# A change to a kernel

A Trainium2 kernel in Tile for eight cores. Each change is traced through the code before it is run; then its result is given, and at the end why.

## The inputs

From the reference program:

~~~python
kernel_name = 'mk_adj_resnorm_d2_adj_256_227f5c'
def setup_float32(seed: int = 0):
    np.random.seed(seed)
    _w = jnp.asarray
    def _rec_inputs():
        import jax
        import jax.numpy as jnp
        _gk = jax.random.key(0)
        x = -0.0003929 + 0.9999 * jax.random.normal(jax.random.fold_in(_gk, 1), (8, 2048, 256), jnp.float32)
        _w = (1.0 + jnp.arange(2048, dtype=jnp.float32)) ** -0.5
        _w = _w / _w.mean()
        _pij = jnp.clip(0.00195312 * _w[:, None] * _w[None, :], 0.0, 1.0)
        _a = jax.random.uniform(jax.random.fold_in(_gk, 2), (2048, 2048)) < _pij
        _a = jnp.logical_or(_a, jnp.swapaxes(_a, -1, -2))
        _a = jnp.logical_or(_a, jnp.eye(2048, dtype=bool))
        _af = _a.astype(jnp.float32)
        _af = _af * jax.random.uniform(jax.random.fold_in(_gk, 3), (2048, 2048), jnp.float32, 0.05, 1)
        adj = _af
        return x, adj
    x, adj = _rec_inputs()
    def _L0_gnn_setup():
        import jax, jax.numpy as jnp
        import numpy as np
        EPS = 1e-05
        def _batchnorm(x, gamma, beta):
            mu = jnp.mean(x, axis=0)
            var = jnp.var(x, axis=0)
            return (x - mu) * jax.lax.rsqrt(var + EPS) * gamma + beta
        key = jax.random.key(0)
        ks = jax.random.split(key, 4)
        b, n, d, h, o = (32, 2048, 256, 512, 256)
        features = jax.random.normal(ks[0], (b, n, d), dtype=jnp.float32)
        A = jax.random.uniform(ks[1], (n, n), dtype=jnp.float32)
        lim1 = float(np.sqrt(6.0 / (d + h)))
        W1 = jax.random.uniform(ks[2], (h, d), minval=-lim1, maxval=lim1, dtype=jnp.float32)
        b1 = jnp.zeros((h,), jnp.float32)
        lim2 = float(np.sqrt(6.0 / (h + o)))
        W2 = jax.random.uniform(ks[3], (o, h), minval=-lim2, maxval=lim2, dtype=jnp.float32)
        b2 = jnp.zeros((o,), jnp.float32)
        g1 = jnp.ones((h,), jnp.float32)
        be1 = jnp.zeros((h,), jnp.float32)
        g2 = jnp.ones((o,), jnp.float32)
        be2 = jnp.zeros((o,), jnp.float32)
        return {'features': features, 'A': A, 'W1': W1, 'b1': b1, 'g1': g1, 'be1': be1, 'W2': W2, 'b2': b2, 'g2': g2, 'be2': be2}
    _L0_gnn_all = _L0_gnn_setup()
    _L0_gnn_in = {k: v for k, v in _L0_gnn_all.items() if k in ('W1', 'b1', 'g1', 'be1', 'W2', 'b2', 'g2', 'be2', )}
    del _L0_gnn_all
    def _L1_gnn_setup():
        import jax, jax.numpy as jnp
        import numpy as np
        B, N, IN_DIM, OUT_DIM, H = (2, 4096, 256, 256, 4)
        HEAD_DIM = OUT_DIM // H
        EDGE_P = 0.01
        key = jax.random.key(0)
        k1, k2, k3 = jax.random.split(key, 3)
        h = jax.random.normal(k1, (B, N, IN_DIM), dtype=jnp.float32)
        W = jax.random.normal(k2, (IN_DIM, 3 * OUT_DIM), dtype=jnp.float32) / np.sqrt(IN_DIM)
        adj = (jax.random.uniform(k3, (N, N)) < EDGE_P).astype(jnp.float32)
        adj = jnp.maximum(adj, jnp.eye(N, dtype=jnp.float32))
        return {'h': h, 'W': W, 'adj': adj}
    _L1_gnn_all = _L1_gnn_setup()
    _L1_gnn_in = {k: v for k, v in _L1_gnn_all.items() if k in ('W', )}
    del _L1_gnn_all
    return {
        "x": x,
        "adj": adj,
        "L0_gnn_W1": _L0_gnn_in["W1"],
        "L0_gnn_b1": _L0_gnn_in["b1"],
        "L0_gnn_g1": _L0_gnn_in["g1"],
        "L0_gnn_be1": _L0_gnn_in["be1"],
        "L0_gnn_W2": _L0_gnn_in["W2"],
        "L0_gnn_b2": _L0_gnn_in["b2"],
        "L0_gnn_g2": _L0_gnn_in["g2"],
        "L0_gnn_be2": _L0_gnn_in["be2"],
        "L1_gnn_W": _L1_gnn_in["W"],
    }
def setup_inputs():
    return {k: jnp.asarray(v).astype(jnp.bfloat16) for k, v in setup_float32(0).items()}
~~~

## The kernel

This version passes the check below.

~~~python
import concourse.bass as bass
from concourse import mybir
FP = mybir.dt.float32
BF = mybir.dt.bfloat16
AF = mybir.ActivationFunctionType
ALU = mybir.AluOpType
AX = mybir.AxisListType
GROUPS = [list(range(8))]
EPS = 1e-5
N = 2048
D = 256
NT = 16
def input_shard_spec():
    return {}
def bc(ap, axis, shape):
    return ap.unsqueeze(axis).to_broadcast(shape)
def after(tc, inst, other, why):
    tc.add_manual_dep(inst.ins, other.ins.name,
                      mybir.DependencyInfo(mybir.DependencyClass.Sync, mybir.DependencyReason.DATA), reason=why)
def kernel(tc, ins, outs):
    nc = tc.nc
    V, S, G, T, SY = nc.vector, nc.scalar, nc.gpsimd, nc.tensor, nc.sync
    x, adj, out = ins["x"], ins["adj"], outs[0]
    W1, W2, W = ins["L0_gnn_W1"], ins["L0_gnn_W2"], ins["L1_gnn_W"]
    cpool = tc.alloc_tile_pool(name="const", bufs=1)
    early = tc.alloc_tile_pool(name="early", bufs=1)
    S.preload_act_table_set("natural_log_exp_and_others")
    pid = SY.partition_id()
    vpid = V.partition_id()
    sh = [early.tile([128, N], BF, name=f"sh{s}") for s in range(2)]
    adjv = adj.rearrange("(p r s) m -> p r s m", r=8, s=2)
    for s in range(2):
        SY.dma_start(out=sh[s][:], in_=adjv[:, bass.ds(pid, 1), s, :].rearrange("p r m -> p (r m)"))
    xb, xlds = [], []
    for b in range(8):
        t = early.tile([128, NT, D], BF, name=f"x{b}")
        xlds.append(SY.dma_start(out=t[:], in_=x[b].rearrange("(p t) d -> p t d", t=NT)))
        xb.append(t)
        if b == 1:
            xown = cpool.tile([128, 8, 2, D], BF, name="xown")
            xv = x.rearrange("b (p r s) d -> p b r (s d)", r=8, s=2)
            lown = SY.dma_start(out=xown[:].rearrange("p b s d -> p b (s d)"),
                                in_=xv[:, :, bass.ds(pid, 1), :].rearrange("p b r f -> p b (r f)"))
            xlds.append(lown)
    for i in range(2, len(xlds)):
        after(tc, xlds[i], xlds[i - 2], "few loads in flight")
    idf = cpool.tile([128, 128], FP, name="idf")
    G.memset(idf[:], 1.0)
    G.affine_select(out=idf[:], in_=idf[:], compare_op=ALU.is_equal, fill=0.0, base=0,
                    pattern=[[-1, 128]], channel_multiplier=1)
    ones = cpool.tile([128, 128], BF, name="ones")
    V.memset(ones[:], 1.0)
    idb = cpool.tile([128, 128], BF, name="idb")
    V.tensor_copy(out=idb[:], in_=idf[:])
    epsc = cpool.tile([128, 1], FP, name="epsc")
    V.memset(epsc[:], EPS)
    onec = cpool.tile([128, 1], FP, name="onec")
    V.memset(onec[:], 1.0)
    sel = {}
    for k in (16, 8, 4):
        sel[k] = cpool.tile([8 * k, k], FP, name=f"sel{k}")
        V.tensor_reduce(out=sel[k][:], in_=idf[0:8 * k, 0:8 * k].rearrange("p (r k) -> p k r", k=k), axis=AX.X, op=ALU.add)
    w1n = early.tile([128, 4, D], BF, name="w1n")
    G.dma_start(out=w1n[:], in_=W1.rearrange("(b p) d -> p b d", p=128))
    w2n = early.tile([128, 2, 512], BF, name="w2n")
    G.dma_start(out=w2n[:], in_=W2.rearrange("(b p) h -> p b h", p=128))
    wq = cpool.tile([128, 2, 768], BF, name="wq")
    G.dma_start(out=wq[:], in_=W.rearrange("(k p) c -> p k c", p=128))
    gb1 = cpool.tile([128, 2, 4], BF, name="gb1")
    G.dma_start(out=gb1[:, 0, :], in_=ins["L0_gnn_g1"].rearrange("(b p) -> p b", p=128))
    G.dma_start(out=gb1[:, 1, :], in_=ins["L0_gnn_be1"].rearrange("(b p) -> p b", p=128))
    gb2 = cpool.tile([128, 2, 2], BF, name="gb2")
    G.dma_start(out=gb2[:, 0, :], in_=ins["L0_gnn_g2"].rearrange("(b p) -> p b", p=128))
    G.dma_start(out=gb2[:, 1, :], in_=ins["L0_gnn_be2"].rearrange("(b p) -> p b", p=128))
    mask = cpool.tile([128, NT, 256], BF, name="mask")
    ATs = early.tile([128, NT, 256], BF, name="ATs")
    w1t = early.tile([128, 2, 512], BF, name="w1t")
    w2t = early.tile([128, 4, D], BF, name="w2t")
    st1 = cpool.tile([128, 4, 4, 6], FP, name="st1")
    st2 = cpool.tile([128, 2, 4, 6], FP, name="st2")
    ps1 = tc.alloc_tile_pool(name="ps1", bufs=1, space=bass.MemoryType.PSUM)
    def gather_sum(pl, k, name):
        pt = ps1.tile([k, 128], FP, name=f"{name}_pt", tag="misc", bufs=2)
        T.transpose(pt[:], pl, idf[:])
        mine = cpool.tile([k, 128], FP, name=f"{name}_mine")
        V.tensor_copy(out=mine[:], in_=pt[:])
        every = cpool.tile([8 * k, 128], FP, name=f"{name}_every")
        with tc.collective(replica_groups=GROUPS, shared_outs=[every[:]], sems=1) as cc:
            (recv,) = cc.sems
            inc = cc.remote_dma_broadcast_einops(every[:], mine[:], remote_sem=recv, repeat="R p f -> S (R p) f")
            trig = cc.last_trigger
            cc.wait_inc(recv, inc, acquire=[every[:]])
        tot = ps1.tile([128, k], FP, name=f"{name}_tot", tag="misc", bufs=2)
        T.matmul(tot[:], lhsT=every[:], rhs=sel[k][:], start=True, stop=True)
        return tot, trig
    shv = [sh[s][:].rearrange("q (p t) -> q t p", t=NT) for s in range(2)]
    rs = cpool.tile([128, 2], FP, name="rs")
    S.activation(ATs[:, 0:8, :].rearrange("p a b -> p (a b)"), sh[0][:], AF.Copy, accum_out=rs[:, 0:1])
    V.tensor_reduce(out=rs[:, 1:2], in_=sh[1][:], axis=AX.X, op=ALU.add)
    dg = cpool.tile([128, 2, 128], FP, name="dg")
    for s in range(2):
        V.tensor_tensor(out=dg[:, s, :],
                        in0=sh[s][:].rearrange("q (p r u) -> q u r p", r=8, u=2)[:, s, bass.ds(vpid, 1), :].rearrange("q r p -> q (r p)"),
                        in1=idf[:], op=ALU.mult)
    dsum = cpool.tile([128, 2], FP, name="dsum")
    V.tensor_reduce(out=dsum[:], in_=dg[:], axis=AX.X, op=ALU.add)
    V.tensor_tensor(out=rs[:], in0=rs[:], in1=dsum[:], op=ALU.subtract)
    cs = ps1.tile([128, 16], FP, name="cs", tag="misc", bufs=2)
    for t in range(NT):
        for s in range(2):
            T.matmul(cs[:, t:t + 1], lhsT=shv[s][:, t, :], rhs=ones[:, 0:1], start=(s == 0), stop=(s == 1))
    pl0 = cpool.tile([128, 16], FP, name="pl0")
    V.tensor_copy(out=pl0[:], in_=cs[:])
    V.tensor_tensor(out=pl0[:, bass.ds(vpid * 2, 2)], in0=pl0[:, bass.ds(vpid * 2, 2)], in1=rs[:], op=ALU.add)
    deg, trig = gather_sum(pl0[:], 16, "deg")
    for ld in xlds[2:4]:
        after(tc, ld, trig, "the exchange goes ahead of the bulk loads")
    dinv = cpool.tile([128, 16], FP, name="dinv")
    S.activation(dinv[:], deg[:], AF.Ln, bias=onec[:])
    S.activation(dinv[:], dinv[:], AF.Exp, scale=-0.5)
    for q in range(4):
        p = ps1.tile([128, 4, 256], BF, name="trp", tag="tr", bufs=2)
        for i in range(4):
            for s in range(2):
                T.transpose(p[:, i, s * 128:(s + 1) * 128], shv[s][:, 4 * q + i, :], idb[:])
        (V.tensor_copy if q % 2 == 0 else S.copy)(out=mask[:, 4 * q:4 * q + 4, :], in_=p[:])
    for b in range(4):
        p = ps1.tile([128, 2, 128], BF, name="wtp", tag="tr", bufs=2)
        for k in range(2):
            T.transpose(p[:, k, :], w1n[:, b, k * 128:(k + 1) * 128], idb[:])
        S.copy(out=w1t[:, :, b * 128:(b + 1) * 128], in_=p[:])
    for b in range(2):
        p = ps1.tile([128, 4, 128], BF, name="wtp2", tag="tr", bufs=2)
        for k in range(4):
            T.transpose(p[:, k, :], w2n[:, b, k * 128:(k + 1) * 128], idb[:])
        S.copy(out=w2t[:, :, b * 128:(b + 1) * 128], in_=p[:])
    for t in range(NT):
        V.tensor_scalar(out=ATs[:, t, :], in0=mask[:, t, :], scalar1=dinv[:, t:t + 1], scalar2=None, op0=ALU.mult)
    down = cpool.tile([128, 2], FP, name="down")
    V.tensor_copy(out=down[:], in_=dinv[:, bass.ds(vpid * 2, 2)])
    dgi = cpool.tile([128, 2, 128], BF, name="dgi")
    for s in range(2):
        V.tensor_scalar(out=dgi[:, s, :], in0=idb[:], scalar1=down[:, s:s + 1], scalar2=None, op0=ALU.mult)
    dbp = ps1.tile([128, 256], FP, name="dbp", tag="misc", bufs=2)
    T.matmul(dbp[:], lhsT=ones[:], rhs=dgi[:].rearrange("p a b -> p (a b)"), start=True, stop=True)
    dbc = cpool.tile([128, 256], FP, name="dbc")
    V.tensor_copy(out=dbc[:], in_=dbp[:])
    h, oT = [], []
    for c in range(4):
        agg = early.tile([128, 2, 2, 256], BF, name="agg", tag="agg", bufs=2)
        for bb in range(2):
            b = 2 * c + bb
            p = ps1.tile([128, 2, 256], FP, name="aggp", tag="agg", bufs=2)
            for d in range(2):
                for t in range(NT):
                    T.matmul(p[:, d, :], lhsT=xb[b][:, t, d * 128:(d + 1) * 128], rhs=ATs[:, t, :], start=(t == 0), stop=False)
                for s in range(2):
                    T.matmul(p[:, d, s * 128:(s + 1) * 128], lhsT=xown[:, b, s, d * 128:(d + 1) * 128], rhs=dgi[:, s, :],
                             start=False, stop=(s == 1))
            V.tensor_tensor(out=agg[:, :, bb, :], in0=p[:], in1=bc(dbc[:], 1, [128, 2, 256]), op=ALU.mult)
        h.append(early.tile([128, 4, 512], BF, name=f"h{c}"))
        for hb in range(4):
            p = ps1.tile([128, 512], FP, name="hp", tag="h", bufs=2)
            for k in range(2):
                T.matmul(p[:], lhsT=w1t[:, k, hb * 128:(hb + 1) * 128], rhs=agg[:, k, :, :].rearrange("p a b -> p (a b)"),
                         start=(k == 0), stop=(k == 1))
            S.copy(out=h[c][:, hb, :], in_=p[:])
            V.bn_stats(out=st1[:, hb, c, :], in_=p[:])
    V.tensor_scalar(out=mask[:], in0=mask[:], scalar1=0.0, scalar2=None, op0=ALU.not_equal)
    def bn_coeffs(st, nb, gb, name):
        mv = cpool.tile([128, nb, 2], FP, name=f"{name}_mv")
        for b in range(nb):
            V.bn_aggr(out=mv[:, b, :], in_=st[:, b, :, :])
        pl = cpool.tile([128, 2, nb], FP, name=f"{name}_pl")
        V.tensor_copy(out=pl[:, 0, :], in_=mv[:, :, 0])
        V.tensor_tensor(out=pl[:, 1, :], in0=mv[:, :, 0], in1=mv[:, :, 0], op=ALU.mult)
        V.tensor_tensor(out=pl[:, 1, :], in0=pl[:, 1, :], in1=mv[:, :, 1], op=ALU.add)
        tot, _ = gather_sum(pl[:].rearrange("p a b -> p (a b)"), 2 * nb, name)
        m = cpool.tile([128, 2, nb], FP, name=f"{name}_m")
        V.tensor_scalar(out=m[:].rearrange("p a b -> p (a b)"), in0=tot[:], scalar1=0.125, scalar2=None, op0=ALU.mult)
        var = cpool.tile([128, nb], FP, name=f"{name}_var")
        V.tensor_tensor(out=var[:], in0=m[:, 0, :], in1=m[:, 0, :], op=ALU.mult)
        V.tensor_tensor(out=var[:], in0=m[:, 1, :], in1=var[:], op=ALU.subtract)
        sc = cpool.tile([128, nb], FP, name=f"{name}_sc")
        S.activation(sc[:], var[:], AF.Ln, bias=epsc[:])
        S.activation(sc[:], sc[:], AF.Exp, scale=-0.5)
        V.tensor_tensor(out=sc[:], in0=sc[:], in1=gb[:, 0, :], op=ALU.mult)
        sf = cpool.tile([128, nb], FP, name=f"{name}_sf")
        V.tensor_tensor(out=sf[:], in0=m[:, 0, :], in1=sc[:], op=ALU.mult)
        V.tensor_tensor(out=sf[:], in0=gb[:, 1, :], in1=sf[:], op=ALU.subtract)
        return sc, sf
    sc1, sf1 = bn_coeffs(st1, 4, gb1, "bn1")
    for c in range(4):
        for b in range(4):
            if b % 2 == 0:
                S.activation(h[c][:, b, :], h[c][:, b, :], AF.Relu, bias=sf1[:, b:b + 1], scale=sc1[:, b:b + 1])
            else:
                V.tensor_scalar(out=h[c][:, b, :], in0=h[c][:, b, :], scalar1=sc1[:, b:b + 1], scalar2=sf1[:, b:b + 1],
                                op0=ALU.mult, op1=ALU.add)
                V.tensor_scalar(out=h[c][:, b, :], in0=h[c][:, b, :], scalar1=0.0, scalar2=None, op0=ALU.max)
        oT.append(cpool.tile([128, 2, 512], BF, name=f"oT{c}"))
        for o in range(2):
            p = ps1.tile([128, 512], FP, name="op", tag="h", bufs=2)
            for k in range(4):
                T.matmul(p[:], lhsT=w2t[:, k, o * 128:(o + 1) * 128], rhs=h[c][:, k, :], start=(k == 0), stop=(k == 3))
            S.copy(out=oT[c][:, o, :], in_=p[:])
            V.bn_stats(out=st2[:, o, c, :], in_=p[:])
    sc2, sf2 = bn_coeffs(st2, 2, gb2, "bn2")
    ds = cpool.tile([128, 2, 128], BF, name="ds")
    dt_ = cpool.tile([128, 2, 128], BF, name="dt")
    for o in range(2):
        V.tensor_scalar(out=ds[:, o, :], in0=idb[:], scalar1=sc2[:, o:o + 1], scalar2=None, op0=ALU.mult)
        V.tensor_scalar(out=dt_[:, o, :], in0=idb[:], scalar1=sf2[:, o:o + 1], scalar2=None, op0=ALU.mult)
    qt, kvs = [], []
    for g in range(8):
        q = cpool.tile([128, 4, 256], BF, name=f"q{g}")
        G.memset(q[:], 0.0)
        qt.append(q)
        kv = cpool.tile([128, 1032], BF, name=f"kvs{g}")
        G.memset(kv[:, 512:1032], 1.0)
        kvs.append(kv)
    ps1.release()
    early.release()
    x1 = xown
    late = tc.alloc_tile_pool(name="late", bufs=1, reuse_waits="tile")
    work = tc.alloc_tile_pool(name="work", bufs=2)
    psr = tc.alloc_tile_pool(name="psr", bufs=8, space=bass.MemoryType.PSUM)
    def stats(z, n, nm):
        st = work.tile([128, n, 6], FP, name=f"{nm}st")
        mv = work.tile([128, n, 2], FP, name=f"{nm}mv")
        for i in range(n):
            V.bn_stats(out=st[:, i, :], in_=z[:, i, :])
            V.bn_aggr(out=mv[:, i, :], in_=st[:, i, :])
        return mv
    def rstd(mv, n, nm):
        r = work.tile([128, n], FP, name=f"{nm}r")
        S.activation(r[:], mv[:, :, 1], AF.Ln, bias=epsc[:])
        S.activation(r[:], r[:], AF.Exp, scale=-0.5)
        return r
    def normalise(E, z, mv, r, dst, n):
        for i in range(n):
            E.tensor_scalar(out=dst[:, i, :], in0=z[:, i, :], scalar1=mv[:, i, 0:1], scalar2=r[:, i:i + 1],
                            op0=ALU.subtract, op1=ALU.mult)
    KVR = 5
    def exchange(g, pieces):
        every = late.tile([128, 8, 1032], BF, name="kvr", tag="kvr", bufs=KVR)
        with tc.collective(replica_groups=GROUPS, shared_outs=[every[:]], sems=len(pieces)) as cc:
            incs = [cc.remote_dma_broadcast_einops(every[:, :, a:b], kvs[g][:, a:b], remote_sem=sem, repeat="R p f -> S p R f")
                    for sem, (a, b) in zip(cc.sems, pieces)]
            for sem, inc, (a, b) in zip(cc.sems, incs, pieces):
                cc.wait_inc(sem, inc, acquire=[every[:, :, a:b]])
        return every
    kvr = {}
    half = cpool.tile([128, 2], FP, name="half")
    V.memset(half[:], -0.5)
    def produce(g, pool, copy):
        z = pool.tile([128, 2, 256], FP, name="z", tag="p")
        T.matmul(z[:], lhsT=idb[:], rhs=xown[:, g, :, :], start=True, stop=False)
        yield
        T.matmul(z[:], lhsT=ones[:], rhs=bc(dt_[:].rearrange("p a b -> p (a b)"), 1, [128, 2, 256]), start=False, stop=False)
        yield
        for i in range(2):
            col = (g % 2) * 256 + i * 128
            for o in range(2):
                T.matmul(z[:, i, o * 128:(o + 1) * 128], lhsT=oT[g // 2][:, o, col:col + 128], rhs=ds[:, o, :],
                         start=False, stop=(i == 1 and o == 1))
        mv = stats(z, 2, "ln1")
        normalise(V, z, mv, rstd(mv, 2, "ln1"), x1[:, g, :, :], 2)
        for _ in range(5):
            yield
        tp = pool.tile([128, 2, 256], BF, name="tp", tag="p")
        for i in range(2):
            for k in range(2):
                T.transpose(tp[:, k, i * 128:(i + 1) * 128], x1[:, g, i, k * 128:(k + 1) * 128], idb[:])
        xt = work.tile([128, 2, 256], BF, name="xt")
        V.tensor_copy(out=xt[:], in_=tp[:])
        for _ in range(3):
            yield
        kk = pool.tile([128, 2, 256], FP, name="kk", tag="p")
        for a in range(2):
            for k in range(2):
                T.matmul(kk[:, a, :], lhsT=wq[:, k, 256 + a * 128:256 + (a + 1) * 128], rhs=xt[:, k, :],
                         start=(k == 0), stop=(k == 1))
            if a == 0:
                yield
        S.copy(out=kvs[g][:, 0:512], in_=kk[:].rearrange("p a n -> p (a n)"))
        yield
        vp = pool.tile([128, 2, 256], FP, name="vp", tag="p")
        for i in range(2):
            for k in range(2):
                T.matmul(vp[:, i, :], lhsT=xt[:, k, i * 128:(i + 1) * 128], rhs=wq[:, k, 512:768], start=(k == 0), stop=(k == 1))
            if i == 0:
                yield
        V.tensor_copy(out=kvs[g][:, 512:1032].rearrange("p (i h d) -> p i h d", i=2, h=4)[:, :, :, 0:64],
                      in_=vp[:].rearrange("p i (h d) -> p i h d", h=4))
        if g < KVR:
            kvr[g] = exchange(g, [(0, 512), (512, 1032)] if g == 0 else [(0, 1032)])
        yield
        qp = pool.tile([128, 2, 256], FP, name="qp", tag="p")
        for a in range(2):
            for k in range(2):
                T.matmul(qp[:, a, :], lhsT=wq[:, k, a * 128:(a + 1) * 128], rhs=xt[:, k, :], start=(k == 0), stop=(k == 1))
            if a == 0:
                yield
        qv = qt[g][:].rearrange("p (a b) n -> p a b n", b=2)
        for b in range(2):
            copy(out=qv[64 * b:64 * b + 64, :, b, :], in_=qp[64 * b:64 * b + 64, :, :])
    LEAD = 3
    with tc.manual_schedule(engines={mybir.EngineType.PE, mybir.EngineType.Pool}):
        pieces = [produce(g, psr, S.copy) for g in range(8)]
        for g in range(8 + LEAD):
            if g < 8:
                for _ in range(3):
                    next(pieces[g])
            if g >= LEAD:
                for _ in pieces[g - LEAD]:
                    pass
    psr.release()
    pss = tc.alloc_tile_pool(name="pss", bufs=3, space=bass.MemoryType.PSUM, reuse_waits="tile")
    psa = tc.alloc_tile_pool(name="psa", bufs=1, space=bass.MemoryType.PSUM, reuse_waits="tile")
    accs, pms = {}, {}
    rc = cpool.tile([128, 8, 2, 4], FP, name="rc")
    WHOLE, HALVES = [0, 1], ([0], [1])
    def scores(g, ii, n, shift=None):
        js, c0, w = ([n], 0, 256) if len(ii) == 2 else ([2 * n, 2 * n + 1], ii[0] * 128, 128)
        s = pss.tile([128, 4, len(js), w], FP, name="s", tag="s")
        for hh in range(4):
            for x_, j in enumerate(js):
                k0 = (hh // 2) * 256 + (j % 2) * 128
                T.matmul(s[:, hh, x_, :], lhsT=kvr[g][:, j // 2, k0:k0 + 128], rhs=qt[g][:, hh, c0:c0 + w], start=True,
                         stop=(shift is None))
                if shift is not None:
                    T.matmul(s[:, hh, x_, :], lhsT=idb[0:4, hh:hh + 1].to_broadcast([4, 128]), rhs=shift[:, c0:c0 + w],
                             start=False, stop=True)
        e = work.tile([128, 4, len(js), w], BF, name="e", tag="e", bufs=3)
        S.activation(e[:], s[:], AF.Exp, scale=0.125)
        pm = work.tile([128, 4, len(js), w], BF, name="pm", tag="pm", bufs=5)
        V.tensor_tensor(out=pm[:], in0=e[:], in1=bc(mask[:, js[0]:js[-1] + 1, c0:c0 + w], 1, [128, 4, len(js), w]), op=ALU.mult)
        pms[g, ii[0], n] = js, pm
    def values(g, ii, n):
        js, pm = pms.pop((g, ii[0], n))
        if n == 0:
            accs[g, ii[0]] = [psa.tile([128, 4, 65], FP, name="acc", tag=f"acc{i}") for i in ii]
        for x_, j in enumerate(js):
            for i in ii:
                c0 = 0 if len(ii) == 1 else i * 128
                for hh in range(4):
                    v0 = 512 + (j % 2) * 260 + hh * 65
                    T.matmul(accs[g, ii[0]][i - ii[0]][:, hh, :], lhsT=pm[:, hh, x_, c0:c0 + 128],
                             rhs=kvr[g][:, j // 2, v0:v0 + 65], start=(j == 0 and hh == 0), stop=(j == NT - 1),
                             skip_group_check=True)
    outv = out.rearrange("b (p r s) d -> b p r (s d)", r=8, s=2)
    def finish(g, ii, quick, flags):
        n, i0 = len(ii), ii[0]
        z = work.tile([128, n, 256], FP, name="z2", tag="z2", bufs=3)
        for i, a in enumerate(accs.pop((g, i0))):
            V.reciprocal(out=rc[:, g, i0 + i, :], in_=a[:, :, 64])
            V.tensor_tensor(out=z[:, i, :].rearrange("p (h d) -> p h d", h=4), in0=a[:, :, 0:64],
                            in1=bc(rc[:, g, i0 + i, :], 2, [128, 4, 64]), op=ALU.mult)
        V.tensor_tensor(out=z[:], in0=z[:], in1=x1[:, g, i0:i0 + n, :], op=ALU.add)
        w = n * 256 + 2 * flags
        y = work.tile([128, w], BF, name="y", tag="y")
        mv = stats(z, n, "ln2")
        yv = y[:, 0:n * 256].rearrange("p (s d) -> p s d", s=n)
        if quick:
            normalise(V, z, mv, rstd(mv, n, "ln2"), yv, n)
        else:
            r = work.tile([128, n], FP, name="ln2p")
            G.tensor_scalar(out=r[:], in0=mv[:, :, 1], scalar1=EPS, scalar2=None, op0=ALU.add)
            G.tensor_tensor(out=r[:], in0=r[:], in1=half[:, 0:n], op=ALU.pow)
            normalise(G, z, mv, r, yv, n)
        if flags:
            safe(y[:, n * 256:w])
        every = late.tile([128, 8, w], BF, name="yr", tag="yr", bufs=2)
        with tc.collective(replica_groups=GROUPS, shared_outs=[every[:]], sems=1) as cc:
            (recv,) = cc.sems
            inc = cc.remote_dma_broadcast_einops(every[:], y[:], remote_sem=recv, repeat="R p f -> S p R f")
            cc.wait_inc(recv, inc, acquire=[every[:]])
        SY.dma_start(out=outv[g][:, :, i0 * 256:(i0 + n) * 256], in_=every[:, :, 0:n * 256])
        return every
    def safe(dst):
        lo = work.tile([128, 64], FP, name="lo")
        flat = rc[:].rearrange("p g i h -> p (g i h)")
        V.tensor_scalar(out=lo[:], in0=flat, scalar1=1e-30, scalar2=None, op0=ALU.is_ge)
        hi = work.tile([128, 64], FP, name="hi")
        V.tensor_scalar(out=hi[:], in0=flat, scalar1=1e20, scalar2=None, op0=ALU.is_le)
        V.tensor_tensor(out=lo[:], in0=lo[:], in1=hi[:], op=ALU.mult)
        V.tensor_reduce(out=dst[:, 0:1], in_=lo[:], axis=AX.X, op=ALU.min)
        V.tensor_copy(out=dst[:, 1:2], in_=dst[:, 0:1])
    steps = [(g, WHOLE, n) for g in range(7) for n in range(NT)] + [(7, ii, n) for ii in HALVES for n in range(8)]
    waiting = []
    def drain(lag):
        last = None
        while len(waiting) > lag:
            g, ii, n = waiting.pop(0)
            values(g, ii, n)
            if n == (15 if len(ii) == 2 else 7):
                last = finish(g, ii, g == 7, g == 7 and ii == [1])
                if g + KVR < 8:
                    kvr[g + KVR] = exchange(g + KVR, [(0, 1032)])
        return last
    with tc.manual_schedule(engines={mybir.EngineType.PE, mybir.EngineType.Pool}):
        for g, ii, n in steps:
            scores(g, ii, n)
            waiting.append((g, ii, n))
            drain({2: 3, 3: 4, 4: 3}.get(n, 2))
        last = drain(0)
    flag = work.tile([128, 1], BF, name="flag")
    V.tensor_reduce(out=flag[:], in_=last[:, :, 256], axis=AX.X, op=ALU.min)
    cnt = psa.tile([1, 1], FP, name="cnt", tag="acc0")
    T.matmul(cnt[:], lhsT=flag[:], rhs=ones[:, 0:1], start=True, stop=True)
    unsafe = work.tile([1, 1], mybir.dt.int32, name="unsafe")
    V.tensor_scalar(out=unsafe[:], in0=cnt[:], scalar1=127.5, scalar2=None, op0=ALU.is_lt)
    redo = nc.values_load(unsafe[0:1, 0:1], min_val=0, max_val=1)
    with tc.If(redo > 0):
        fb = tc.alloc_tile_pool(name="fb", bufs=1)
        for g in range(8):
            kvr[g] = exchange(g, [(0, 1032)])
            shift = fb.tile([4, 2, 128], BF, name="shift", tag="shift", bufs=1)
            for i in range(2):
                pen = fb.tile([128, 8, 256], BF, name="pen", tag="pen", bufs=1)
                for j in range(NT):
                    p = pss.tile([128, 128], BF, name="pent", tag="s")
                    T.transpose(p[:], mask[:, j, i * 128:(i + 1) * 128], idb[:])
                    V.tensor_scalar(out=pen[:, j // 2, (j % 2) * 128:(j % 2) * 128 + 128], in0=p[:], scalar1=1.0, scalar2=3e38,
                                    op0=ALU.subtract, op1=ALU.mult)
                m = fb.tile([128, 4, 8], FP, name="m", tag="m", bufs=2)
                for r in range(8):
                    s = pss.tile([128, 4, 256], FP, name="sm", tag="s")
                    for hh in range(4):
                        k0 = (hh // 2) * 256
                        T.matmul(s[:, hh, :], lhsT=qt[g][:, hh, i * 128:(i + 1) * 128], rhs=kvr[g][:, r, k0:k0 + 256],
                                 start=True, stop=True)
                    for a in range(2):
                        sm = fb.tile([128, 2, 256], FP, name="smm", tag="smm", bufs=1)
                        V.tensor_tensor(out=sm[:], in0=s[:, 2 * a:2 * a + 2, :], in1=bc(pen[:, r, :], 1, [128, 2, 256]), op=ALU.add)
                        V.tensor_reduce(out=m[:, 2 * a:2 * a + 2, r], in_=sm[:], axis=AX.X, op=ALU.max)
                mx = fb.tile([128, 4], FP, name="mx", tag="mx", bufs=2)
                V.tensor_reduce(out=mx[:], in_=m[:], axis=AX.X, op=ALU.max)
                p = pss.tile([4, 128], FP, name="mt", tag="s")
                T.transpose(p[:], mx[:], idf[:])
                V.tensor_scalar(out=shift[:, i, :], in0=p[:], scalar1=-1.0, scalar2=None, op0=ALU.mult)
            for j in range(NT):
                scores(g, WHOLE, j, shift[:].rearrange("h i n -> h (i n)"))
                values(g, WHOLE, j)
            finish(g, WHOLE, True, False)
        fb.release()
    for p in (psa, pss, work, late, cpool):
        p.release()
~~~

## The check

Each version is built for the chip and then run in the instruction-level simulator with its race detector on. The run must end, and the outputs must be finite and agree with the reference within bounds. A version can fail by a data race, a semaphore race, a deadlock, NaN or inf, wrong values, a read of memory that it has not written, or a refusal by the build. The simulator fills memory that was never written with NaN and refuses most reads of bytes that still belong to an earlier tile. Tile gives a tile its slot at its first write; tiles of one tag take their slots in the order in which the code first writes them, while other ready work may be reordered; a deadlock over slots is found when the kernel is built. The race detector takes semaphore waits and drains, with what follows from them, as order. Queue order serves between TensorE's matmuls and transposes, except in the row-tile case below; on another engine it does not order a compute instruction's write after an earlier compute instruction's read, whatever the distance. It also counts as data races, when nothing orders them, two engines on one PSUM bank and 32-partition quadrant, reads included; two matmuls from different row tiles of one tiling mode into one bank and quadrant; and two Pool instructions in which different Q7 cores both read or both write the same 16 partitions, the cores being counted from each operand's start partition. A wait on an engine's compute instruction covers its earlier compute instructions. Most reads of SBUF or PSUM bytes last written under another tensor's name are refused, padding included.

## Change 1, to the kernel above

~~~diff
--- before.py
+++ after.py
@@ -49,16 +49,11 @@
     G.affine_select(out=idf[:], in_=idf[:], compare_op=ALU.is_equal, fill=0.0, base=0,
                     pattern=[[-1, 128]], channel_multiplier=1)
     ones = cpool.tile([128, 128], BF, name="ones")
-    V.memset(ones[:], 1.0)
+    epsc = cpool.tile([128, 1], FP, name="epsc")
+    onec = cpool.tile([128, 1], FP, name="onec")
     idb = cpool.tile([128, 128], BF, name="idb")
-    V.tensor_copy(out=idb[:], in_=idf[:])
-    epsc = cpool.tile([128, 1], FP, name="epsc")
-    V.memset(epsc[:], EPS)
-    onec = cpool.tile([128, 1], FP, name="onec")
-    V.memset(onec[:], 1.0)
-    sel = {}
-    for k in (16, 8, 4):
-        sel[k] = cpool.tile([8 * k, k], FP, name=f"sel{k}")
+    sel = {k: cpool.tile([8 * k, k], FP, name=f"sel{k}") for k in (16, 8, 4)}
+    def select(k):
         V.tensor_reduce(out=sel[k][:], in_=idf[0:8 * k, 0:8 * k].rearrange("p (r k) -> p k r", k=k), axis=AX.X, op=ALU.add)
     w1n = early.tile([128, 4, D], BF, name="w1n")
     G.dma_start(out=w1n[:], in_=W1.rearrange("(b p) d -> p b d", p=128))
@@ -94,43 +89,57 @@
         T.matmul(tot[:], lhsT=every[:], rhs=sel[k][:], start=True, stop=True)
         return tot, trig
     shv = [sh[s][:].rearrange("q (p t) -> q t p", t=NT) for s in range(2)]
+    rr = cpool.tile([128, 2, 2], FP, name="rr")
+    dg = cpool.tile([128, 2, 128], FP, name="dg")
+    dsum = cpool.tile([128, 2], FP, name="dsum")
     rs = cpool.tile([128, 2], FP, name="rs")
-    S.activation(ATs[:, 0:8, :].rearrange("p a b -> p (a b)"), sh[0][:], AF.Copy, accum_out=rs[:, 0:1])
-    V.tensor_reduce(out=rs[:, 1:2], in_=sh[1][:], axis=AX.X, op=ALU.add)
-    dg = cpool.tile([128, 2, 128], FP, name="dg")
+    pl0 = cpool.tile([128, 16], FP, name="pl0")
+    cs = ps1.tile([128, 2, 16], FP, name="cs", tag="misc", bufs=2)
     for s in range(2):
+        for t in range(NT):
+            T.matmul(cs[:, s, t:t + 1], lhsT=shv[s][:, t, :], rhs=ones[:, 0:1], start=True, stop=True)
+    def diag(s):
         V.tensor_tensor(out=dg[:, s, :],
                         in0=sh[s][:].rearrange("q (p r u) -> q u r p", r=8, u=2)[:, s, bass.ds(vpid, 1), :].rearrange("q r p -> q (r p)"),
                         in1=idf[:], op=ALU.mult)
-    dsum = cpool.tile([128, 2], FP, name="dsum")
-    V.tensor_reduce(out=dsum[:], in_=dg[:], axis=AX.X, op=ALU.add)
-    V.tensor_tensor(out=rs[:], in0=rs[:], in1=dsum[:], op=ALU.subtract)
-    cs = ps1.tile([128, 16], FP, name="cs", tag="misc", bufs=2)
-    for t in range(NT):
-        for s in range(2):
-            T.matmul(cs[:, t:t + 1], lhsT=shv[s][:, t, :], rhs=ones[:, 0:1], start=(s == 0), stop=(s == 1))
-    pl0 = cpool.tile([128, 16], FP, name="pl0")
-    V.tensor_copy(out=pl0[:], in_=cs[:])
-    V.tensor_tensor(out=pl0[:, bass.ds(vpid * 2, 2)], in0=pl0[:, bass.ds(vpid * 2, 2)], in1=rs[:], op=ALU.add)
-    deg, trig = gather_sum(pl0[:], 16, "deg")
-    for ld in xlds[2:4]:
+    with tc.manual_schedule(engines={mybir.EngineType.DVE}):
+        V.memset(ones[:], 1.0)
+        V.memset(epsc[:], EPS)
+        V.memset(onec[:], 1.0)
+        V.memset(rr[:], 0.0)
+        S.activation(ATs[:, 0:8, :].rearrange("p a b -> p (a b)"), sh[0][:], AF.Copy, accum_out=rr[:, 0, 0:1])
+        S.activation(ATs[:, 0:4, :].rearrange("p a b -> p (a b)"), sh[1][:, 1024:2048], AF.Copy, accum_out=rr[:, 1, 0:1])
+        V.tensor_copy(out=idb[:], in_=idf[:])
+        select(16)
+        diag(0)
+        V.tensor_reduce(out=rr[:, 1, 1:2], in_=sh[1][:, 0:1024], axis=AX.X, op=ALU.add)
+        diag(1)
+        V.tensor_reduce(out=dsum[:], in_=dg[:], axis=AX.X, op=ALU.add)
+        V.tensor_reduce(out=pl0[:], in_=cs[:].rearrange("p s t -> p t s"), axis=AX.X, op=ALU.add)
+        V.tensor_reduce(out=rs[:], in_=rr[:], axis=AX.X, op=ALU.add)
+        V.tensor_tensor(out=rs[:], in0=rs[:], in1=dsum[:], op=ALU.subtract)
+        V.tensor_tensor(out=pl0[:, bass.ds(vpid * 2, 2)], in0=pl0[:, bass.ds(vpid * 2, 2)], in1=rs[:], op=ALU.add)
+        deg, trig = gather_sum(pl0[:], 16, "deg")
+    select(8)
+    select(4)
+    for ld in xlds[1:3]:
         after(tc, ld, trig, "the exchange goes ahead of the bulk loads")
     dinv = cpool.tile([128, 16], FP, name="dinv")
     S.activation(dinv[:], deg[:], AF.Ln, bias=onec[:])
     S.activation(dinv[:], dinv[:], AF.Exp, scale=-0.5)
     for q in range(4):
-        p = ps1.tile([128, 4, 256], BF, name="trp", tag="tr", bufs=2)
+        p = ps1.tile([128, 4, 256], BF, name="trp", tag="w", bufs=3)
         for i in range(4):
             for s in range(2):
                 T.transpose(p[:, i, s * 128:(s + 1) * 128], shv[s][:, 4 * q + i, :], idb[:])
         (V.tensor_copy if q % 2 == 0 else S.copy)(out=mask[:, 4 * q:4 * q + 4, :], in_=p[:])
     for b in range(4):
-        p = ps1.tile([128, 2, 128], BF, name="wtp", tag="tr", bufs=2)
+        p = ps1.tile([128, 2, 128], BF, name="wtp", tag="w", bufs=3)
         for k in range(2):
             T.transpose(p[:, k, :], w1n[:, b, k * 128:(k + 1) * 128], idb[:])
         S.copy(out=w1t[:, :, b * 128:(b + 1) * 128], in_=p[:])
     for b in range(2):
-        p = ps1.tile([128, 4, 128], BF, name="wtp2", tag="tr", bufs=2)
+        p = ps1.tile([128, 4, 128], BF, name="wtp2", tag="w", bufs=3)
         for k in range(4):
             T.transpose(p[:, k, :], w2n[:, b, k * 128:(k + 1) * 128], idb[:])
         S.copy(out=w2t[:, :, b * 128:(b + 1) * 128], in_=p[:])
@@ -150,7 +159,7 @@
         agg = early.tile([128, 2, 2, 256], BF, name="agg", tag="agg", bufs=2)
         for bb in range(2):
             b = 2 * c + bb
-            p = ps1.tile([128, 2, 256], FP, name="aggp", tag="agg", bufs=2)
+            p = ps1.tile([128, 2, 256], FP, name="aggp", tag="z", bufs=3)
             for d in range(2):
                 for t in range(NT):
                     T.matmul(p[:, d, :], lhsT=xb[b][:, t, d * 128:(d + 1) * 128], rhs=ATs[:, t, :], start=(t == 0), stop=False)
@@ -160,7 +169,7 @@
             V.tensor_tensor(out=agg[:, :, bb, :], in0=p[:], in1=bc(dbc[:], 1, [128, 2, 256]), op=ALU.mult)
         h.append(early.tile([128, 4, 512], BF, name=f"h{c}"))
         for hb in range(4):
-            p = ps1.tile([128, 512], FP, name="hp", tag="h", bufs=2)
+            p = ps1.tile([128, 512], FP, name="hp", tag="w", bufs=3)
             for k in range(2):
                 T.matmul(p[:], lhsT=w1t[:, k, hb * 128:(hb + 1) * 128], rhs=agg[:, k, :, :].rearrange("p a b -> p (a b)"),
                          start=(k == 0), stop=(k == 1))
@@ -200,11 +209,18 @@
                 V.tensor_scalar(out=h[c][:, b, :], in0=h[c][:, b, :], scalar1=0.0, scalar2=None, op0=ALU.max)
         oT.append(cpool.tile([128, 2, 512], BF, name=f"oT{c}"))
         for o in range(2):
-            p = ps1.tile([128, 512], FP, name="op", tag="h", bufs=2)
+            p = ps1.tile([128, 512], FP, name="op", tag="w", bufs=3)
             for k in range(4):
                 T.matmul(p[:], lhsT=w2t[:, k, o * 128:(o + 1) * 128], rhs=h[c][:, k, :], start=(k == 0), stop=(k == 3))
             S.copy(out=oT[c][:, o, :], in_=p[:])
             V.bn_stats(out=st2[:, o, c, :], in_=p[:])
+    LEAD = 3
+    zs = {}
+    def skip(g):
+        zs[g] = ps1.tile([128, 2, 256], FP, name="z", tag="z", bufs=3)
+        T.matmul(zs[g][:], lhsT=idb[:], rhs=xown[:, g, :, :], start=True, stop=False)
+    for g in range(LEAD):
+        skip(g)
     sc2, sf2 = bn_coeffs(st2, 2, gb2, "bn2")
     ds = cpool.tile([128, 2, 128], BF, name="ds")
     dt_ = cpool.tile([128, 2, 128], BF, name="dt")
@@ -219,12 +235,10 @@
         kv = cpool.tile([128, 1032], BF, name=f"kvs{g}")
         G.memset(kv[:, 512:1032], 1.0)
         kvs.append(kv)
-    ps1.release()
     early.release()
     x1 = xown
     late = tc.alloc_tile_pool(name="late", bufs=1, reuse_waits="tile")
     work = tc.alloc_tile_pool(name="work", bufs=2)
-    psr = tc.alloc_tile_pool(name="psr", bufs=8, space=bass.MemoryType.PSUM)
     def stats(z, n, nm):
         st = work.tile([128, n, 6], FP, name=f"{nm}st")
         mv = work.tile([128, n, 2], FP, name=f"{nm}mv")
@@ -253,12 +267,9 @@
     kvr = {}
     half = cpool.tile([128, 2], FP, name="half")
     V.memset(half[:], -0.5)
-    def produce(g, pool, copy):
-        z = pool.tile([128, 2, 256], FP, name="z", tag="p")
-        T.matmul(z[:], lhsT=idb[:], rhs=xown[:, g, :, :], start=True, stop=False)
-        yield
+    def rows(g):
+        z = zs[g]
         T.matmul(z[:], lhsT=ones[:], rhs=bc(dt_[:].rearrange("p a b -> p (a b)"), 1, [128, 2, 256]), start=False, stop=False)
-        yield
         for i in range(2):
             col = (g % 2) * 256 + i * 128
             for o in range(2):
@@ -266,56 +277,53 @@
                          start=False, stop=(i == 1 and o == 1))
         mv = stats(z, 2, "ln1")
         normalise(V, z, mv, rstd(mv, 2, "ln1"), x1[:, g, :, :], 2)
-        for _ in range(5):
-            yield
-        tp = pool.tile([128, 2, 256], BF, name="tp", tag="p")
+    xts = {}
+    def turn(g):
+        tp = ps1.tile([128, 2, 256], BF, name="tp", tag="w", bufs=3)
         for i in range(2):
             for k in range(2):
                 T.transpose(tp[:, k, i * 128:(i + 1) * 128], x1[:, g, i, k * 128:(k + 1) * 128], idb[:])
-        xt = work.tile([128, 2, 256], BF, name="xt")
-        V.tensor_copy(out=xt[:], in_=tp[:])
-        for _ in range(3):
-            yield
-        kk = pool.tile([128, 2, 256], FP, name="kk", tag="p")
+        xts[g] = work.tile([128, 2, 256], BF, name="xt")
+        V.tensor_copy(out=xts[g][:], in_=tp[:])
+    def keys(g):
+        xt = xts[g]
+        kk = ps1.tile([128, 2, 256], FP, name="kk", tag="w", bufs=3)
         for a in range(2):
             for k in range(2):
                 T.matmul(kk[:, a, :], lhsT=wq[:, k, 256 + a * 128:256 + (a + 1) * 128], rhs=xt[:, k, :],
                          start=(k == 0), stop=(k == 1))
-            if a == 0:
-                yield
         S.copy(out=kvs[g][:, 0:512], in_=kk[:].rearrange("p a n -> p (a n)"))
-        yield
-        vp = pool.tile([128, 2, 256], FP, name="vp", tag="p")
+        vp = ps1.tile([128, 2, 256], FP, name="vp", tag="w", bufs=3)
         for i in range(2):
             for k in range(2):
                 T.matmul(vp[:, i, :], lhsT=xt[:, k, i * 128:(i + 1) * 128], rhs=wq[:, k, 512:768], start=(k == 0), stop=(k == 1))
-            if i == 0:
-                yield
-        V.tensor_copy(out=kvs[g][:, 512:1032].rearrange("p (i h d) -> p i h d", i=2, h=4)[:, :, :, 0:64],
-                      in_=vp[:].rearrange("p i (h d) -> p i h d", h=4))
+        (V.tensor_copy if g % 2 == 0 else S.copy)(
+            out=kvs[g][:, 512:1032].rearrange("p (i h d) -> p i h d", i=2, h=4)[:, :, :, 0:64],
+            in_=vp[:].rearrange("p i (h d) -> p i h d", h=4))
         if g < KVR:
             kvr[g] = exchange(g, [(0, 512), (512, 1032)] if g == 0 else [(0, 1032)])
-        yield
-        qp = pool.tile([128, 2, 256], FP, name="qp", tag="p")
+    def queries(g):
+        xt = xts.pop(g)
+        qp = ps1.tile([128, 2, 256], FP, name="qp", tag="w", bufs=3)
         for a in range(2):
             for k in range(2):
                 T.matmul(qp[:, a, :], lhsT=wq[:, k, a * 128:(a + 1) * 128], rhs=xt[:, k, :], start=(k == 0), stop=(k == 1))
-            if a == 0:
-                yield
         qv = qt[g][:].rearrange("p (a b) n -> p a b n", b=2)
         for b in range(2):
-            copy(out=qv[64 * b:64 * b + 64, :, b, :], in_=qp[64 * b:64 * b + 64, :, :])
-    LEAD = 3
+            S.copy(out=qv[64 * b:64 * b + 64, :, b, :], in_=qp[64 * b:64 * b + 64, :, :])
     with tc.manual_schedule(engines={mybir.EngineType.PE, mybir.EngineType.Pool}):
-        pieces = [produce(g, psr, S.copy) for g in range(8)]
-        for g in range(8 + LEAD):
-            if g < 8:
-                for _ in range(3):
-                    next(pieces[g])
-            if g >= LEAD:
-                for _ in pieces[g - LEAD]:
-                    pass
-    psr.release()
+        for g in range(LEAD):
+            rows(g)
+        turn(0)
+        for g in range(8):
+            if g < 7:
+                turn(g + 1)
+            keys(g)
+            if g + LEAD < 8:
+                skip(g + LEAD)
+                rows(g + LEAD)
+            queries(g)
+    ps1.release()
     pss = tc.alloc_tile_pool(name="pss", bufs=3, space=bass.MemoryType.PSUM, reuse_waits="tile")
     psa = tc.alloc_tile_pool(name="psa", bufs=1, space=bass.MemoryType.PSUM, reuse_waits="tile")
     accs, pms = {}, {}
@@ -334,7 +342,7 @@
                              start=False, stop=True)
         e = work.tile([128, 4, len(js), w], BF, name="e", tag="e", bufs=3)
         S.activation(e[:], s[:], AF.Exp, scale=0.125)
-        pm = work.tile([128, 4, len(js), w], BF, name="pm", tag="pm", bufs=5)
+        pm = work.tile([128, 4, len(js), w], BF, name="pm", tag="pm", bufs=6)
         V.tensor_tensor(out=pm[:], in0=e[:], in1=bc(mask[:, js[0]:js[-1] + 1, c0:c0 + w], 1, [128, 4, len(js), w]), op=ALU.mult)
         pms[g, ii[0], n] = js, pm
     def values(g, ii, n):
@@ -399,11 +407,15 @@
                 if g + KVR < 8:
                     kvr[g + KVR] = exchange(g + KVR, [(0, 1032)])
         return last
+    def lag(ii, n):
+        if len(ii) == 1:
+            return (3, 3, 3, 4, 5, 4, 3, 2)[n]
+        return 3 if n < 3 or n > 11 else 4 if n == 3 or n > 8 else 5
     with tc.manual_schedule(engines={mybir.EngineType.PE, mybir.EngineType.Pool}):
         for g, ii, n in steps:
             scores(g, ii, n)
             waiting.append((g, ii, n))
-            drain({2: 3, 3: 4, 4: 3}.get(n, 2))
+            drain(lag(ii, n))
         last = drain(0)
     flag = work.tile([128, 1], BF, name="flag")
     V.tensor_reduce(out=flag[:], in_=last[:, :, 256], axis=AX.X, op=ALU.min)
~~~

### Trace

1. The hunks in the order of the diff.
 - Constants: `ones`, `epsc`, `onec`, `idb` keep their `cpool.tile` lines but lose their writes here. `sel` becomes a dict of tiles, and its reduction moves into `select(k)`.
 - Degree block: `rr` [128,2,2] is new, and `cs` becomes [128,2,16] under "misc". The `cs` matmuls come first, and then a DVE `manual_schedule` holds the moved memsets, reductions and `gather_sum`. The trigger now holds `xlds[1:3]`.
 - PSUM tags: "tr", "h" and "agg" become "w" (3) and "z" (3).
 - `skip(g)` opens z groups before bn2. `ps1` lives on and `psr` is gone.
 - `produce` is split into `rows`, `turn`, `keys`, `queries`, with V copies alternating between DVE and ACT.
 - `pm` goes from 5 to 6 buffers, and `lag` replaces the lag table.

2. Who writes the constants before they are read? The old lines `V.memset(ones[:], 1.0)`, `V.memset(epsc[:], EPS)`, `V.memset(onec[:], 1.0)` and `V.tensor_copy(out=idb[:], in_=idf[:])` stood directly behind the tiles. In the new code all four stand inside `with tc.manual_schedule(engines={mybir.EngineType.DVE}):`. Every read traced between the tile lines and that block therefore needs checking.

3. Between the two stand the DMA loads of `w1n` through `gb2`, tile declarations, the definition of `gather_sum`, and `shv`. Next come the new tiles, and then this loop:
 `for s in range(2): for t in range(NT): T.matmul(cs[:, s, t:t + 1], lhsT=shv[s][:, t, :], rhs=ones[:, 0:1], start=True, stop=True)`.
 This loop is executed Python, not a function body. It traces 32 matmuls: first s=0, t=0 into column 0; a middle one s=1, t=0 into column 16; last s=1, t=15 into column 31. Each reads `ones[:, 0:1]`.

4. Has anything written `ones` by then? Its only writer in the kernel is `V.memset(ones[:], 1.0)`, the first line of the later `manual_schedule` block. `def diag(s)` lies between and writes nothing. So at the first matmul `ones` has no earlier write.

5. Could the dependency still come out as write, then read? Tile derives its read-after-write, write-after-read and write-after-write edges from the history of accesses as instructions are traced. At the first matmul that history for `ones` holds no write, so no RAW edge arises. When the memset is traced, 32 reads lie before it, so its edge is a write after those reads: the memset must wait for the matmuls. `manual_schedule` names the DVE only and orders DVE instructions; it cannot turn that edge round. The tile also gets its slot only at its first write, which here is the memset, so the matmuls read a tile that has no bytes of its own yet. Whether the builder reports this at once or lets the read run, the fault is a read of memory never written, and the simulator would find NaN there. This is certain on every schedule.

6. Do the other moved constants have the same trouble? `idb` is first read by the `trp` transposes, after the block. `onec` is read by the `dinv` Ln, after it. `epsc` is read in `bn_coeffs`. `sel[16]` is written by `select(16)` before `gather_sum(pl0[:], 16, "deg")`, and `select(8)` and `select(4)` follow well before bn2 and bn1 use them. All four close on those lines; only `ones` is out of order.

7. Is `rr` complete? `V.memset(rr[:], 0.0)` covers four columns. The accumulators then write [0,0] and [1,0], the reduction writes [1,1], and [0,1] stays 0. The halves of `sh[1]`, 1024:2048 and 0:1024, sum to the full row. The two ACT copies overlap in `ATs[:, 0:4, :]`, but both are traced before the later write of `ATs` and are tracked.

8. Does splitting `cs` by s with `start=True` lose data? By the Trainium skill's PSUM page a first matmul clears bits of the bank, not data, and overwrites its own columns. The 32 columns are disjoint and each has one matmul, so they survive. `cs[:].rearrange("p s t -> p t s")` reduced over X then gives [128,16], as `pl0` expects. This part closes.

9. Do the PSUM banks fit? misc 2 + w 3 + z 3 = 8 banks, each tile at most 2 KiB per partition. After `ps1.release()`, "s" has three buffers of 4 KiB, 6 banks, and acc0 and acc1 add 2: 8 again.

10. Can the z slots stall? `skip(0..2)` fill three slots after the last `aggp`. In the loop at g=0, `skip(3)` needs z0, whose readers in `rows(0)` are traced earlier; at g=4, `skip(7)` needs z4, also finished by `rows(4)`. Each z owns a bank, so no open group loses its bits to another. For "w", each tile is evacuated by an already traced copy. No cycle appears.

11. Does `xt` hold with two buffers? `turn(1)` runs before `keys(0)` and `queries(0)`, so two are live; `turn(2)` comes after `queries(0)`. This fits.

12. Does `pm` hold? At lag 5 the new score makes six waiting before `drain` pops one, and there are six buffers. For whole groups n=4..8 reach lag 5. At the change of group, lag 3 at n=0..2 pops (g,15) at n=2, before (g+1,0) is popped, so acc0 passes on in order. In the halves the list reaches 5 at n=4 only. It closes.

13. Does holding `xlds[1]` on the trigger make a cycle? The trigger depends on `mine`, which comes from `pl0`, from `sh` and the constants, not on x1 or `xown`. No cycle follows from those lines.

14. Weighing. The changes in slots, banks and lags close. The deciding fault is the read of `ones[:, 0:1]` by the `cs` matmuls, traced before its sole writer `V.memset(ones[:], 1.0)`. It is met at the first PE work of the kernel and does not depend on timing. The forecast is a read of memory that was never written; a build error or NaN are the lesser forms in which the same fault could show.

Verdict before the run: it reads memory that it has not written, or goes out of bounds (chance of passing: 3 in 100).

### Result

The version read memory that it had not written, or went out of bounds.

~~~text
concourse.bass_interp.WorkerFailure: Worker process crashed during simulation: 1 (exit code 1), 2 (exit code 1), 3 (exit code 1), 4 (exit code 1), 5 (exit code 1), 6 (exit code 1), 7 (exit code 1), 8 (exit code 1)
Worker 1 raised RuntimeError: Attempt to read data for sbuf tensor ones_130 (id: 18) accessed memory that's uninitialized
(The other workers' errors are in this exception's `raised`, and on stderr.)
~~~

## Trying a fix

Steps 3 to 5 of the trace already found this fault. The message's `ones_130` is the tile `ones`, read uninitialized on worker 1; the first line lists all eight workers as crashed. A repair must have the memset of `ones` traced before the 32 `cs` matmuls; moving that one line back does so and leaves the ordered DVE block otherwise whole.

~~~diff
--- before.py
+++ after.py
@@ -50,4 +50,5 @@
                     pattern=[[-1, 128]], channel_multiplier=1)
     ones = cpool.tile([128, 128], BF, name="ones")
+    V.memset(ones[:], 1.0)
     epsc = cpool.tile([128, 1], FP, name="epsc")
     onec = cpool.tile([128, 1], FP, name="onec")
@@ -104,5 +105,4 @@
                         in1=idf[:], op=ALU.mult)
     with tc.manual_schedule(engines={mybir.EngineType.DVE}):
-        V.memset(ones[:], 1.0)
         V.memset(epsc[:], EPS)
         V.memset(onec[:], 1.0)
~~~

With the memset traced first, each `cs` matmul waits for it and reads ones. `idb`, `onec`, `epsc` and the three `sel` tiles are written before their reads. PSUM stays at 8 banks, and `pm` holds six tiles at lag 5. What remains is a fault that the first one hid, such as the z tiles left open over the bn2 exchange. That looks closed, so passing is likely. Chance of passing: 82 in 100.

The patched version passed the check.

The run confirms that the 32 `cs` matmuls now read a written `ones`, and that no second fault shows in the simulator; the patched version was not run on a chip. The patch cures the fault: the read gets a write to wait for, with no order beyond that. It gives up only the place of this one memset in the ordered DVE block. The printed code shows no other such place.

## Why change 1 failed

Tile orders a read only behind writes already traced; a write traced later is put behind the read instead. The rule comes from the order of accesses in the code. Before the change, the memset directly behind the tile's declaration protected these lines.

A chip would be harmed too (not run): TensorE would take whatever bytes lay in that SBUF as the moving operand, spoiling the degree sums and `dinv` unless they happened to be ones.

The trace in hindsight. Step 12 says that in the halves the list reaches 5 at n=4 only. That is true of the list after `drain`, but not of the count before it, which decides how many buffers are live: the list then stands at six at n=5 and at five at n=6. Six buffers still hold this, so the step's conclusion stands. Steps 3 to 5 decided the case. Step 5 left open whether the builder or the run would object; the result settles that the program built and the simulator refused the read. The trace named no second fault. The patched version keeps the rest of the change, so the checks of slots, banks and lags in steps 8 to 13 are borne out by its pass as far as the simulator goes.

To carry over. When a change moves an initialising write later or a read earlier, check that each read of the tile is still traced after the write, loops at top level included, since Tile orders a read only behind writes already traced.
